# A change to a kernel

A Trainium2 kernel in raw Bass. Each change is traced through the code before it is run; then its result is given, and at the end why.

## The inputs

From the reference program:

~~~python
kernel_name = 'mk_xattn_ffn_d1_seqx_r8_38d9ca'
~~~

The reference program's inputs, by name, type and shape:

~~~text
x: float32 [8, 256, 256]
ctx_2048: float32 [8, 1601, 256]
L0_xattn_W_fc: float32 [256, 256]
L0_xattn_b_fc: float32 [256]
L0_xattn_W_q: float32 [256, 256]
L0_xattn_b_q: float32 [256]
L0_xattn_W_k: float32 [256, 256]
L0_xattn_b_k: float32 [256]
L0_xattn_W_v: float32 [256, 256, 1, 1]
L0_xattn_b_v: float32 [256]
L0_ffn_gate_w: float32 [256, 8]
L0_ffn_base_gate_up: float32 [256, 1024]
L0_ffn_base_down: float32 [512, 256]
L0_ffn_expert_gate_up: float32 [8, 256, 1024]
L0_ffn_expert_down: float32 [8, 512, 256]
~~~

## The kernel

This version passes the check below. Parts that the changes do not touch are left out, as marked.

~~~python
from contextlib import ExitStack
import concourse.bass as bass
from concourse import mybir
F32 = mybir.dt.float32
F32R = mybir.dt.float32r
ALU = mybir.AluOpType
ACT = mybir.ActivationFunctionType
AX = mybir.AxisListType
P = 128
B = 8
NQ = 256
NK = 1601
D = 256
KC = D // P
H = 16
DH = D // H
PAIRS = H // 2
EPS = 1e-5
QT = NQ // P
KT = -(-NK // P)
VS = DH + 1
VW = H * VS + 32 - VS
CHUNKS = [(0, NQ)] + [(o, 256) for o in range(0, NK - 65, 256)] + [(NK - 66, 66)]
NCH = len(CHUNKS)
RANGES = [(0, 402), (402, 400), (802, 400), (NK - 400, 400)]
# ... lines 26 to 64 stand in the diff
    return c, k0 - CHUNKS[c][0], min(P, NK - k0)
def setup(nc, t, x, weights, w_q, b_v):
    with ExitStack() as tmp:
        wraw = tmp.enter_context(nc.sbuf_tensor("wraw", [P, 3, KC, D], F32))
        xall = tmp.enter_context(nc.sbuf_tensor("xall", [P, B * QT, D], F32))
        stats = tmp.enter_context(nc.sbuf_tensor("stats", [P, B * QT, 6], F32))
        mv = tmp.enter_context(nc.sbuf_tensor("mv", [P, B * QT, 2], F32))
        half = tmp.enter_context(nc.sbuf_tensor("half", [P, B * QT], F32))
        vare = tmp.enter_context(nc.sbuf_tensor("vare", [P, B * QT], F32))
        w_in = [tmp.enter_context(nc.semaphore(f"w_in{i}")) for i in range(3)]
        x_all_in = tmp.enter_context(nc.semaphore("x_all_in"))
        small_in = tmp.enter_context(nc.semaphore("small_in"))
        w_hi_done = tmp.enter_context(nc.semaphore("w_hi_done"))
        w_lo_done = tmp.enter_context(nc.semaphore("w_lo_done"))
        stats_done = tmp.enter_context(nc.semaphore("stats_done"))
        var_done = tmp.enter_context(nc.semaphore("var_done"))
        rstd_done = tmp.enter_context(nc.semaphore("rstd_done"))
        set_done = tmp.enter_context(nc.semaphore("set_done"))
        ones_done = tmp.enter_context(nc.semaphore("ones_done"))
        with nc.Block() as block:
            @block.sync
            def _(sp):
                sp.dma_start(xall[:, :, :], x.rearrange("b (t p) d -> p (b t) d", p=P)).then_inc(x_all_in, 16)
                for i, w in enumerate(weights):
                    sp.dma_start(wraw[:, i, :, :], w.rearrange("(c p) n -> p c n", p=P)).then_inc(w_in[i], 16)
                for i, bias in enumerate(t.bias_in):
                    sp.dma_start(t.bias[:, i, :], bias.rearrange("(c p) -> p c", p=P),
                                 allow_slow_non_contiguous=True).then_inc(small_in, 16)
                sp.dma_start(t.bv[:, :], b_v.partition_broadcast(P)).then_inc(small_in, 16)
                sp.dma_start(t.wq[:, :, :], w_q.rearrange("(c p) n -> p c n", p=P)).then_inc(small_in, 16)
                sp.wait_ge(small_in, 16 * (len(t.bias_in) + 2))
            @block.gpsimd
            def _(pool):
                pool.memset(t.ident[:, :], 0.0).then_inc(set_done, 1)
                pool.memset(half[:, :], -0.5).then_inc(set_done, 1)
                pool.wait_ge(set_done, 1)
                pool.affine_select(out=t.ident[:, :], in_=t.ident[:, :], compare_op=ALU.not_equal, fill=1.0,
                                   base=0, pattern=[[-1, P]], channel_multiplier=1).then_inc(set_done, 1)
                for par in range(2):
                    pool.wait_ge(set_done, 3 + 3 * par)
                    pool.memset(t.qst[par][:, :, :].bitcast(F32), 0.0).then_inc(set_done, 1)
                    pool.wait_ge(set_done, 4 + 3 * par)
                    pool.memset(t.kst[par][96:97, :, :].bitcast(F32), 1.0).then_inc(set_done, 1)
                    pool.wait_ge(set_done, 5 + 3 * par)
                    pool.memset(t.v[par][:, :, :], 1.0).then_inc(set_done, 1)
                pool.wait_ge(var_done, 1)
                pool.wait_ge(set_done, 2)
                pool.tensor_tensor(t.rstd[:, :], vare[:, :], half[:, :], ALU.pow).then_inc(rstd_done, 1)
                pool.wait_ge(rstd_done, 1)
                pool.wait_ge(set_done, 9)
            @block.vector
            def _(dve):
                dve.wait_ge(x_all_in, 16)
                for i in range(B * QT):
                    dve.bn_stats(stats[:, i, :], xall[:, i, :]).then_inc(stats_done, 1)
                dve.wait_ge(stats_done, B * QT)
                for i in range(B * QT):
                    dve.bn_aggr(mv[:, i, :], stats[:, i, :]).then_inc(stats_done, 1)
                dve.wait_ge(stats_done, 2 * B * QT)
                dve.tensor_scalar(vare[:, :], mv[:, :, 1], EPS, None, ALU.add).then_inc(var_done, 1)
                dve.tensor_copy(t.mean[:, :], mv[:, :, 0]).then_inc(var_done, 1)
                for i in range(3):
                    dve.wait_ge(w_hi_done, i + 1)
                    dve.tensor_tensor(t.wlo[:, i, :, :], wraw[:, i, :, :], t.whi[:, i, :, :].bitcast(F32),
                                      ALU.subtract).then_inc(w_lo_done, 1)
                dve.wait_ge(w_lo_done, 3)
                dve.wait_ge(var_done, 2)
            @block.scalar
            def _(act):
                for i in range(3):
                    act.wait_ge(w_in[i], 16)
                    act.activation(t.whi[:, i, :, :], wraw[:, i, :, :], ACT.Copy).then_inc(w_hi_done, 1)
def attention(nc, t, x, ctx_t, x1):
    with ExitStack() as ctx:
        def sb(name, shape, dt):
            return ctx.enter_context(nc.sbuf_tensor(name, shape, dt))
        def sem(name):
            return ctx.enter_context(nc.semaphore(name))
        raw = sb("raw", [P, KC, 256], F32)
        chi = sb("chi", [P, KC, 256], F32R)
        clo = sb("clo", [P, KC, 256], F32R)
        fc = sb("fc", [P, KC, 256], F32)
        fhi = sb("fhi", [P, KC, 256], F32R)
        flo = sb("flo", [P, KC, 256], F32R)
        phi = sb("phi", [P, KC, 256], F32R)
        plo = sb("plo", [P, KC, 256], F32R)
        xn = fc
        res = [sb(f"res{i}", [P, QT, D], F32) for i in range(2)]
        prob = [sb(f"prob{i}", [P, 4 * NQ], F32) for i in range(2)]
        accsb = sb("accsb", [P, NQ], F32)
        att = accsb[:, 0:P].rearrange("p (q j d) -> p q j d", q=QT, d=DH)
        rec = sb("rec", [P, QT, 4], F32)
        mx = sb("mx", [P, HQ, len(RANGES)], F32)
# ... lines 158 to 167 stand in the diff
        xb_done = sem("xb_done")
        hi_c = sem("hi_c")
        lo_c = sem("lo_c")
        hi_f = sem("hi_f")
        lo_f = sem("lo_f")
        phi_done = sem("phi_done")
# ... lines 174 to 207 stand in the diff
                                          fc[:, k, q * P:(q + 1) * P], t.ident[:, :])
            elif kind == "proj" and c == 0:
                for m in range(KC):
                    for k in range(KC):
                        mm = pe.matmul(bank[:, m * 256:m * 256 + NQ], t.wq[:, k, m * P:(m + 1) * P], fc[:, k, :],
                                       start=(k == 0), stop=(k == KC - 1))
            elif kind in ("fc", "proj"):
                w = CHUNKS[c][1]
                if kind == "fc":
                    pe.wait_ge(lo_c, NCH * b + c + 1)
                    wi, hi, lo = 0, chi, clo
                else:
                    pe.wait_ge(lo_f, (NCH - 1) * b + c)
                    wi, hi, lo = 1, fhi, flo
                for m in range(KC):
                    i = 0
                    for k in range(KC):
                        for wt, mov in ((t.whi, hi), (t.whi, lo), (t.wlo, hi)):
                            mm = pe.matmul(bank[:, m * 256:m * 256 + w], wt[:, wi, k, m * P:(m + 1) * P],
                                           mov[:, k, 0:w], start=(i == 0), stop=(i == 3 * KC - 1))
                            i += 1
            elif kind == "val":
                pe.wait_ge(lo_f, (NCH - 1) * b + c)
                tiles = [kt for kt in range(KT) if key_tile(kt)[0] == c]
                for j, kt in enumerate(tiles):
                    _, o, rows = key_tile(kt)
                    i = 0
                    for k in range(KC):
                        for a, wt in ((fhi, t.whi), (fhi, t.wlo), (flo, t.whi)):
                            mm = pe.matmul(bank[0:rows, j * D:(j + 1) * D], a[:, k, o:o + rows],
                                           wt[:, 2, k, :], start=(i == 0), stop=(i == 3 * KC - 1))
                            i += 1
            elif kind == "score":
                r, hq = divmod(c, HQ)
                if hq == 0:
# ... lines 243 to 251 stand in the diff
            mm.then_inc(side_full, 1)
        def act_load(act, b, c):
            o, w = CHUNKS[c]
            act.wait_ge(lo_c, NCH * b + c)
            act.dma_start(raw[:, :, 0:w], ctx_t[b].rearrange("(k p) n -> p k n", p=P)[:, :, o:o + w])\
               .then_inc(raw_in, 16)
# ... lines 258 to 295 stand in the diff
                w = CHUNKS[c][1]
                after(act, stack_in, b * STACK_SUM[NCH] + STACK_SUM[c], first and c == 0)
                for m in range(KC):
                    op = act.activation(phi[:, m, 0:w], bank[:, m * 256:m * 256 + w], ACT.Identity,
                                        bias=t.bias[:, 1 if c == 0 else 2, m:m + 1])
                op.then_inc(phi_done, 1)
                if 0 < c < NCH - 3:
                    act_load(act, b, c + 3)
            elif kind == "val":
                tiles = [kt for kt in range(KT) if key_tile(kt)[0] == c]
                rows = key_tile(tiles[0])[2]
                k = len(tiles)
# ... lines 308 to 344 stand in the diff
                mean, rstd = t.mean[:, bass.ds(QT * b + q, 1)], t.rstd[:, bass.ds(QT * b + q, 1)]
                dve.tensor_scalar(xn[:, q, :], res[par][:, q, :], mean, rstd, ALU.subtract, ALU.mult).then_inc(xn_done, 1)
        def pool_side(pool, b, par, first):
            def low_chunk(c):
                w = CHUNKS[c][1]
                pool.wait_ge(hi_c, NCH * b + c + 1)
                pool.tensor_tensor(clo[:, :, 0:w], raw[:, :, 0:w], chi[:, :, 0:w].bitcast(F32),
                                   ALU.subtract).then_inc(lo_c, 1)
            def low_fc(c):
                w = CHUNKS[c][1]
                pool.wait_ge(hi_f, (NCH - 1) * b + c)
                pool.tensor_tensor(flo[:, :, 0:w], fc[:, :, 0:w], fhi[:, :, 0:w].bitcast(F32),
                                   ALU.subtract).then_inc(lo_f, 1)
            pool.wait_ge(xn_done, QT * (b + 1))
            for q in range(QT):
                op = pool.tensor_tensor(res[par][:, q, :], res[par][:, q, :], t.bv[:, :], ALU.add)
            op.then_inc(xb_done, 1)
            low_chunk(0)
            for c in range(NCH):
                if c + 1 < NCH:
                    low_chunk(c + 1)
                if c > 0:
                    low_fc(c)
# ... lines 368 to 393 stand in the diff
        def pe_scores(pe, b, par, s, first):
            g, kt = divmod(s, KT)
            rows = key_tile(kt)[2]
            if s == 0:
                pe.wait_ge(row_in, 16 * (b + 1))
            after(pe, exp_done, STEPS * b + s - 1, first and s < 2)
            for i in range(2):
                mm = pe.matmul(st[s % 2][0:rows, i * 2 * NQ:(i + 1) * 2 * NQ],
                               t.kst[par][0:97, 2 * g + i, kt * P:kt * P + rows],
                               t.qst[par][0:97, 2 * g + i, :], start=True, stop=True)
            mm.then_inc(st_full, 1)
        def pe_values(pe, b, par, s, first):
            g, kt = divmod(s, KT)
# ... lines 407 to 438 stand in the diff
        def sp_store(sp, b, par):
            sp.wait_ge(x1_ready, GROUPS * (b + 1))
            sp.dma_start(x1[b].rearrange("(t p) d -> p t d", p=P), res[par][:, :, :]).then_inc(x1_out, 16)
        def batches(eng, body):
            body(0, 0, True, False)
            with eng.Fori(0, B // 2 - 1) as i:
# ... lines 445 to 460 stand in the diff
            def _(pool):
                pool_side(pool, 0, 0, True)
                with pool.Fori(0, B // 2 - 1) as i:
                    pool_side(pool, 2 * i + 1, 1, False)
                    pool_side(pool, 2 * i + 2, 0, False)
                pool_side(pool, B - 1, 1, False)
            @block.scalar
            def _(act):
                def body(b, par, first, last):
# ... lines 470 to 527 stand in the diff
FT = I // P
T = B * NQ // P
TW = 512
TC = B * NQ // TW
def ffn(nc, ident, x1, gate_w, gate_up, down, out):
    with ExitStack() as ctx:
        def sb(name, shape, dt):
            return ctx.enter_context(nc.sbuf_tensor(name, shape, dt))
        def sem(name):
            return ctx.enter_context(nc.semaphore(name))
        y = sb("y", [P, T, D], F32)
        stats = sb("stats2", [P, T, 6], F32)
        mv = sb("mv2", [P, T, 2], F32)
        vare = sb("vare2", [P, T], F32)
        half = sb("half2", [P, T], F32)
        rstd = sb("rstd2", [P, T], F32)
        xn = sb("xn2", [P, 2, D], F32)
        xnt = sb("xnt", [P, KC, T * P], F32)
        gw = sb("gw", [P, KC, E], F32)
        lt = sb("lt", [E, T * P], F32)
        top = sb("top", [P, T], F32)
        ex = sb("ex", [P, T, E], F32)
        pr = sb("pr", [P, T, E], F32)
        beats = sb("beats", [P, T, E, E], F32)
        rank = sb("rank", [P, T, E], F32)
        comb = sb("comb", [P, T, E + 1], F32)
        wgu = [sb(f"wgu{i}", [P, KC, 2 * I], F32) for i in range(2)]
        wdn = [sb(f"wdn{i}", [P, FT, D], F32) for i in range(2)]
        sil = [sb(f"sil{i}", [P, TW], F32) for i in range(2)]
        h = [sb(f"h{i}", [P, FT, TW], F32) for i in range(2)]
        pg = [ctx.enter_context(nc.psum_tensor(f"pg{i}", [P, TW], F32)) for i in range(2)]
        pu = [ctx.enter_context(nc.psum_tensor(f"pu{i}", [P, TW], F32)) for i in range(2)]
        py = [ctx.enter_context(nc.psum_tensor(f"py{i}", [P, D], F32)) for i in range(4)]
        y_in = sem("y_in")
        gw_in = sem("gw_in")
        w_in = [sem("ew_in0"), sem("ew_in1")]
        out_done = sem("out_done")
        st_done = sem("st_done")
        v_done = sem("v_done")
        half_done = sem("half_done")
        r_done = sem("r_done")
        n_done = sem("n_done")
        turned = sem("turned")
        xnt_done = sem("xnt_done")
        logit_full = sem("logit_full")
# ... lines 573 to 583 left out
        def after(eng, s, value, first):
            if not first:
                eng.wait_ge(s, value)
        def experts(eng, body):
            body(0, 0, True)
            body(1, 1, False)
            with eng.Fori(1, E // 2) as i:
# ... lines 591 to 593 left out
        with nc.Block() as block:
            @block.sync
            def _(sp):
                sp.dma_start(y[:, :, :], x1.rearrange("b (t p) d -> p (b t) d", p=P)).then_inc(y_in, 16)
                sp.dma_start(gw[:, :, :], gate_w.rearrange("(k p) e -> p k e", p=P)).then_inc(gw_in, 16)
                def load(e, par, first):
                    after(sp, y_full, T * (e - 1), first)
                    sp.dma_start(wgu[par][:, :, :], gate_up[e].rearrange("(k p) n -> p k n", p=P))\
                      .then_inc(w_in[par], 16)
                    sp.dma_start(wdn[par][:, :, :], down[e].rearrange("(k p) n -> p k n", p=P))\
# ... lines 604 to 606 left out
                with sp.Fori(1, E // 2) as i:
# ... lines 608 to 610 left out
                sp.wait_ge(y_done, (E + 1) * T)
                sp.dma_start(out.rearrange("b (t p) d -> p (b t) d", p=P), y[:, :, :]).then_inc(out_done, 16)
                sp.wait_ge(out_done, 16)
            @block.gpsimd
            def _(pool):
# ... lines 616 to 621 left out
            def _(dve):
# ... lines 623 to 634 left out
                dve.tensor_scalar(vare[:, :], mv[:, :, 1], EPS, None, ALU.add).then_inc(v_done, 1)
                dve.wait_ge(r_done, 1)
                for i in range(T):
                    if i >= 2:
                        dve.wait_ge(turned, i - 1)
                    dve.tensor_scalar(xn[:, i % 2, :], y[:, i, :], mv[:, i, 0:1], rstd[:, i:i + 1],
                                      ALU.subtract, ALU.mult).then_inc(n_done, 1)
# ... lines 642 to 644 left out
                dve.tensor_tensor(ex[:, :, :], logits, top[:, :].unsqueeze(2).broadcast_to([P, T, E]),
                                  ALU.subtract).then_inc(sub_done, 1)
                dve.wait_ge(exp_done, 1)
                link(dve.tensor_reduce(top[:, :], ex[:, :, :], AX.X, ALU.add))
                link(dve.reciprocal(top[:, :], top[:, :]))
                link(dve.tensor_tensor(pr[:, :, :], ex[:, :, :], top[:, :].unsqueeze(2).broadcast_to([P, T, E]),
                                       ALU.mult))
                for e in range(E):
                    if e > 0:
                        dve.tensor_tensor(beats[:, :, e, 0:e], pr[:, :, e:e + 1].broadcast_to([P, T, e]),
                                          pr[:, :, 0:e], ALU.is_gt)
                    op = dve.tensor_tensor(beats[:, :, e, e:E], pr[:, :, e:e + 1].broadcast_to([P, T, E - e]),
                                           pr[:, :, e:E], ALU.is_ge)
                link(op)
                link(dve.tensor_reduce(rank[:, :, :], beats[:, :, :, :].rearrange("p t a b -> p t b a"), AX.X,
                                       ALU.add))
                link(dve.scalar_tensor_tensor(comb[:, :, 0:E], in0=rank[:, :, :], scalar=2.5, in1=pr[:, :, :],
                                              op0=ALU.is_lt, op1=ALU.mult))
                link(dve.tensor_reduce(top[:, :], comb[:, :, 0:E], AX.X, ALU.add))
                link(dve.reciprocal(top[:, :], top[:, :]))
                link(dve.tensor_tensor(comb[:, :, 0:E], comb[:, :, 0:E],
                                       top[:, :].unsqueeze(2).broadcast_to([P, T, E]), ALU.mult))
                dve.wait_ge(half_done, 2)
                def body(e, par, first):
                    for c in range(TC):
                        n = TC * e + c
                        for f in range(FT):
                            dve.wait_ge(sil_done, FT * n + f + 1)
                            if f == 0:
                                after(dve, y_full, 4 * (n - 1), first and c < 2)
                            dve.tensor_tensor(h[c % 2][:, f, :], sil[f % 2][:, :], pu[f % 2][:, :],
                                              ALU.mult).then_inc(h_done, 1)
                        for q in range(4):
# ... lines 678 to 680 left out
                            dve.scalar_tensor_tensor(y[:, t, :], in0=py[q][:, :], scalar=w, in1=y[:, t, :],
                                                     op0=ALU.mult, op1=ALU.add).then_inc(y_done, 1)
                experts(dve, body)
            @block.scalar
            def _(act):
                for i in range(T):
                    act.wait_ge(turned, i + 1)
                    act.activation(xnt[:, :, i * P:(i + 1) * P],
                                   py[i % 4][:, :].rearrange("p (k q) -> p k q", k=KC), ACT.Copy)\
                       .then_inc(xnt_done, 1)
                for c in range(TC):
                    act.wait_ge(logit_full, c + 1)
                    act.activation(lt[:, c * TW:(c + 1) * TW], pu[c % 2][0:E, :], ACT.Copy).then_inc(lt_done, 1)
                act.wait_ge(sub_done, 1)
                act.activation(ex[:, :, :], ex[:, :, :], ACT.Exp).then_inc(exp_done, 1)
                def body(e, par, first):
                    for c in range(TC):
                        n = TC * e + c
                        for f in range(FT):
                            act.wait_ge(g_full, FT * n + f + 1)
                            after(act, h_done, FT * n + f - 1, first and c == 0 and f < 2)
# ... lines 702 to 704 left out
            def _(pe):
                for i in range(T):
# ... lines 707 to 709 left out
                    for k in range(KC):
                        mm = pe.transpose(py[i % 4][:, k * P:(k + 1) * P], xn[:, i % 2, k * P:(k + 1) * P],
                                          ident[:, :])
                    mm.then_inc(turned, 1)
                pe.wait_ge(gw_in, 16)
                pe.wait_ge(xnt_done, T)
                for c in range(TC):
                    if c >= 2:
                        pe.wait_ge(lt_done, c - 1)
                    for k in range(KC):
                        mm = pe.matmul(pu[c % 2][0:E, :], gw[:, k, :], xnt[:, k, c * TW:(c + 1) * TW],
                                       start=(k == 0), stop=(k == KC - 1))
                    mm.then_inc(logit_full, 1)
                pe.wait_ge(lt_done, TC)
                for i in range(T):
                    mm = pe.transpose(pg[0][:, i * E:(i + 1) * E], lt[:, i * P:(i + 1) * P], ident[0:E, 0:E])
                mm.then_inc(lt_turned, 1)
                pe.wait_ge(sub_done, 1)
                def body(e, par, first):
                    pe.wait_ge(w_in[par], 16 * (e + 2 - par))
                    for c in range(TC):
                        n = TC * e + c
                        for f in range(FT):
                            after(pe, h_done, FT * n + f - 1, first and c == 0 and f < 2)
                            for dst, o in ((pg[f % 2], f * P), (pu[f % 2], I + f * P)):
                                for k in range(KC):
                                    mm = pe.matmul(dst[:, :], wgu[par][:, k, o:o + P],
                                                   xnt[:, k, c * TW:(c + 1) * TW], start=(k == 0),
                                                   stop=(k == KC - 1))
                            mm.then_inc(g_full, 1)
                        pe.wait_ge(h_done, FT * (n + 1))
                        for q in range(4):
                            after(pe, y_done, 4 * (n - 1) + q + 1, first and c == 0)
                            for f in range(FT):
                                mm = pe.matmul(py[q][:, :], h[c % 2][:, f, q * P:(q + 1) * P], wdn[par][:, f, :],
                                               start=(f == 0), stop=(f == FT - 1))
                            mm.then_inc(y_full, 1)
# ... lines 747 to 749 left out
def attend(nc, x, ctx_t, w_fc, b_fc, w_q, b_q, w_k, b_k, w_v, b_v, x1, ident):
    with ExitStack() as ctx:
        def sb(name, shape, dt):
            return ctx.enter_context(nc.sbuf_tensor(name, shape, dt))
        t = Kept()
        t.kst = [sb(f"kst{i}", [P, PAIRS, NK], F32R) for i in range(2)]
        t.qst = [sb(f"qst{i}", [P, PAIRS, 2 * NQ], F32R) for i in range(2)]
        t.v = [sb(f"v{i}", [P, KT, VW], F32) for i in range(2)]
        t.whi = sb("whi", [P, 3, KC, D], F32R)
        t.wlo = sb("wlo", [P, 3, KC, D], F32R)
        t.wq = sb("wq", [P, KC, D], F32)
        t.bias = sb("bias", [P, 3, KC], F32)
        t.bias_in = [b_fc, b_q, b_k]
        t.bv = sb("bv", [P, D], F32)
        t.ident = ident
        t.mean = sb("mean", [P, B * QT], F32)
        t.rstd = sb("rstd", [P, B * QT], F32)
        setup(nc, t, x, [w_fc, w_k, w_v], w_q, b_v)
        attention(nc, t, x, ctx_t, x1)
def program(nc, x, ctx_t, w_fc, b_fc, w_q, b_q, w_k, b_k, w_v, b_v, gate_w, gate_up, down, out):
    x1 = nc.dram_tensor("x1", [B, NQ, D], F32).ap()
    with nc.sbuf_tensor("ident", [P, P], F32) as ident:
        attend(nc, x, ctx_t, w_fc, b_fc, w_q, b_q, w_k, b_k, w_v, b_v, x1, ident)
        ffn(nc, ident, x1, gate_w, gate_up, down, out)
def kernel(**inputs):
# ... lines 775 to 790 left out
    ins = [nc.dram_tensor(n, v.shape, mybir.dt.from_np(v.dtype), kind="ExternalInput").ap()
           for n, v in arrays.items()]
    out = nc.dram_tensor("out", (B, NQ, D), F32, kind="ExternalOutput").ap()
# ... lines 794 to 796 left out
~~~

## The check

Each version is built for the chip and then run in the instruction-level simulator with its race detector on. The run must end, and the outputs must be finite and agree with the reference within bounds. A version can fail by a data race, a semaphore race, a deadlock, NaN or inf, wrong values, a read of memory that it has not written, or a refusal by the build. The simulator fills memory that was never written with NaN and refuses most reads of bytes that still belong to an earlier tile. The race detector takes semaphore waits and drains, with what follows from them, as order. Queue order serves between TensorE's matmuls and transposes, except in the row-tile case below; on another engine it does not order a compute instruction's write after an earlier compute instruction's read, whatever the distance. It also counts as data races, when nothing orders them, two engines on one PSUM bank and 32-partition quadrant, reads included; two matmuls from different row tiles of one tiling mode into one bank and quadrant; and two Pool instructions in which different Q7 cores both read or both write the same 16 partitions, the cores being counted from each operand's start partition. A wait on an engine's compute instruction covers its earlier compute instructions. Most reads of SBUF or PSUM bytes last written under another tensor's name are refused, padding included.

## Change 1, to the kernel above

~~~diff
--- before.py
+++ after.py
@@ -26,39 +26,54 @@
 HQ = H * QT
 GROUPS = 4
 STEPS = GROUPS * KT
-CHUNK_RATE = 0.75
+CHUNK_RATE = 0.7
+MOST = 5
 def side_order():
-    chunk = [("turn", 0), ("fc", 0), ("resid", 0), ("proj", 0), ("fc", 1)]
+    chunk = [("turn", 0), ("turn", 1), ("fc", 0), ("resid", 0), ("proj", 0), ("fc", 1)]
     for c in range(2, NCH):
         chunk += [("fc", c), ("proj", c - 1), ("val", c - 1)]
     chunk += [("proj", NCH - 1), ("val", NCH - 1)]
     score = [("score", n) for n in range(len(RANGES) * HQ)]
     need = [next(c for c in range(1, NCH) if min(CHUNKS[c][0] + CHUNKS[c][1], NK) >= o + w) for o, w in RANGES]
-    steps = [[] for _ in range(STEPS)]
+    steps = [[] for _ in range(STEPS + 1)]
     done, nc_, ns_ = {}, 0, 0
     for s in range(STEPS - 3):
+        if s % KT == 2 and s > KT:
+            steps[s].append(("out", s // KT - 1))
         while nc_ < len(chunk) and nc_ <= s * CHUNK_RATE:
             steps[s].append(chunk[nc_])
             done[chunk[nc_]] = s
             nc_ += 1
-        left = STEPS - 4 - s
-        quota = -(-(len(score) - ns_) // max(left, 1)) if s >= 10 else 0
-        quota = min(quota, 5)
+        quota = min(-(-(len(score) - ns_) // (STEPS - 3 - s)), MOST) if s >= 10 else 0
         for _ in range(quota):
-            if ns_ < len(score) and s >= done.get(("proj", need[ns_ // HQ]), STEPS) + 3:
+            if ns_ < len(score) and s >= done.get(("proj", need[ns_ // HQ]), STEPS) + 4:
                 steps[s].append(score[ns_])
                 ns_ += 1
     assert nc_ == len(chunk) and ns_ == len(score), (nc_, ns_)
     steps[STEPS - 2].append(("turnmax", 0))
-    return steps
-SIDE = side_order()
+    steps[STEPS].append(("out", GROUPS - 1))
+    return steps, done["proj", NCH - 1] + 3
+SIDE, DUP_STEP = side_order()
 UNITS = [u for step in SIDE for u in step]
 NU = len(UNITS)
 UNIT_AT = {u: n for n, u in enumerate(UNITS)}
-assert NU % 2 == 0
-FIRST_UNIT = [sum(len(x) for x in SIDE[:s]) for s in range(STEPS + 1)]
-STACK_DMAS = {c: 24 if c == 0 else 12 for c in range(NCH)}
+BANKS = 3
+assert NU % BANKS == 0, NU
+FIRST_UNIT = [sum(len(x) for x in SIDE[:s]) for s in range(STEPS + 2)]
+LAST_DUP = FIRST_UNIT[DUP_STEP + 1] - 1
+STACK_DMAS = {c: 16 if c == 0 else 8 for c in range(NCH)}
 STACK_SUM = [16 * sum(STACK_DMAS[i] for i in range(c)) for c in range(NCH + 1)]
+def units_before(n, phase, bank=None):
+    def runs(u):
+        return phase == "beside" or (u[0] == "out") == (phase == "last")
+    return sum(runs(u) for i, u in enumerate(UNITS[:n]) if bank in (None, i % BANKS))
+def units_until(b, n, phase, bank=None):
+    if phase == "alone":
+        return units_before(n, phase, bank)
+    whole = NU if bank is None else NU // BANKS
+    return units_before(NU, "alone", bank) + whole * (b - 1) + units_before(n, phase, bank)
+def chunk_lead(c):
+    return max(CHUNKS[c - 1][0] + CHUNKS[c - 1][1] - CHUNKS[c][0], 0) if c > 1 else 0
 def key_tile(kt):
     k0 = kt * P
     c = min(1 + k0 // 256, NCH - 1)
@@ -158,10 +173,10 @@
         mxr = sb("mxr", [P, HQ], F32)
         mrow = sb("mrow", [HQ, P], F32R)
         st = [ctx.enter_context(nc.psum_tensor(f"st{i}", [P, 4 * NQ], F32)) for i in range(2)]
-        acc = [ctx.enter_context(nc.psum_tensor(f"acc{i}", [P, 512], F32)) for i in range(2)]
-        side = [ctx.enter_context(nc.psum_tensor(f"side{i}", [P, 512], F32)) for i in range(2)]
+        acc = ctx.enter_context(nc.psum_tensor("acc", [P, 512], F32))
+        side = [ctx.enter_context(nc.psum_tensor(f"side{i}", [P, 512], F32)) for i in range(BANKS)]
         side_full = sem("side_full")
-        side_free = [sem("side_free0"), sem("side_free1")]
+        side_free = [sem(f"side_free{i}") for i in range(BANKS)]
         raw_in = sem("raw_in")
         x_in = sem("x_in")
         xn_done = sem("xn_done")
@@ -174,34 +189,32 @@
         stack_in = sem("stack_in")
         row_in = sem("row_in")
         mx_done = sem("mx_done")
+        dup_done = sem("dup_done")
         st_full = sem("st_full")
         exp_done = sem("exp_done")
         pv_done = sem("pv_done")
         acc_out = sem("acc_out")
-        ot_full = sem("ot_full")
         rec_done = sem("rec_done")
-        norm_done = sem("norm_done")
         x1_ready = sem("x1_ready")
         x1_out = sem("x1_out")
         def after(eng, s, value, first):
             if not first:
                 eng.wait_ge(s, value)
-        def unit_full(eng, b, n):
-            eng.wait_ge(side_full, b * NU + n + 1)
-        def unit_out(eng, b, n):
-            eng.wait_ge(side_free[n % 2], b * (NU // 2) + n // 2 + 1)
-        def pe_unit(pe, b, par, n, first):
+        def unit_full(eng, b, n, phase):
+            eng.wait_ge(side_full, units_until(b, n, phase) + 1)
+        def unit_out(eng, b, n, phase):
+            eng.wait_ge(side_free[n % BANKS], units_until(b, n, phase, n % BANKS) + 1)
+        def pe_unit(pe, b, par, n, phase):
             kind, c = UNITS[n]
-            bank = side[n % 2]
-            after(pe, side_free[n % 2], b * (NU // 2) + n // 2, first and n < 2)
+            bank = side[n % BANKS]
+            after(pe, side_free[n % BANKS], units_until(b, n, phase, n % BANKS), phase == "alone" and
+                  units_before(n, phase, n % BANKS) == 0)
             if kind == "turn":
                 pe.wait_ge(xn_done, QT * b + QT)
-                for k in range(KC):
-                    for q in range(QT):
-                        mm = pe.transpose(bank[:, (k * QT + q) * P:(k * QT + q + 1) * P],
-                                          xn[:, q, k * P:(k + 1) * P], t.ident[:, :])
+                for q in range(QT):
+                    mm = pe.transpose(bank[:, q * P:(q + 1) * P], xn[:, q, c * P:(c + 1) * P], t.ident[:, :])
             elif kind == "resid":
-                unit_out(pe, b, UNIT_AT["fc", 0])
+                unit_out(pe, b, UNIT_AT["fc", 0], phase)
                 for q in range(QT):
                     for k in range(KC):
                         mm = pe.transpose(bank[:, q * D + k * P:q * D + (k + 1) * P],
@@ -243,9 +256,14 @@
                     o, w = RANGES[r]
                     last = next(i for i in range(1, NCH) if min(CHUNKS[i][0] + CHUNKS[i][1], NK) >= o + w)
                     pe.wait_ge(stack_in, b * STACK_SUM[NCH] + STACK_SUM[last + 1])
+                    pe.wait_ge(dup_done, NCH * b + last + 1)
                 o, w = RANGES[r]
                 mm = pe.matmul(bank[:, 0:w], t.qst[par][0:96, hq // 4, (hq % 4) * P:(hq % 4 + 1) * P],
                                t.kst[par][0:96, hq // 4, o:o + w], start=True, stop=True)
+            elif kind == "out":
+                pe.wait_ge(acc_out, GROUPS * (b - 1) + c + 1)
+                for q in range(QT):
+                    mm = pe.transpose(bank[:, q * P:(q + 1) * P], accsb[:, q * P:(q + 1) * P], t.ident[:, :])
             else:
                 pe.wait_ge(mx_done, b + 1)
                 mm = pe.transpose(bank[0:HQ, 0:P], mxr[:, :], t.ident[:, :])
@@ -258,38 +276,40 @@
         def act_chunk_high(act, c):
             w = CHUNKS[c][1]
             act.activation(chi[:, :, 0:w], raw[:, :, 0:w], ACT.Copy).then_inc(hi_c, 1)
-        def act_fc_high(act, b, c):
+        def act_fc_high(act, b, c, phase):
             w = CHUNKS[c][1]
-            unit_out(act, b, UNIT_AT["fc", c])
+            unit_out(act, b, UNIT_AT["fc", c], phase)
             act.activation(fhi[:, :, 0:w], fc[:, :, 0:w], ACT.Copy).then_inc(hi_f, 1)
-        def act_unit(act, b, par, n, first):
+        def act_unit(act, b, par, n, phase):
             kind, c = UNITS[n]
-            bank = side[n % 2]
-            if kind in ("resid", "score"):
+            bank, free = side[n % BANKS], side_free[n % BANKS]
+            first = phase == "alone"
+            if kind in ("resid", "score", "out"):
                 return
-            unit_full(act, b, n)
+            unit_full(act, b, n, phase)
             if kind == "turn":
                 after(act, lo_c, NCH * b, first)
-                act.activation(raw[:, :, :], bank[:, :].rearrange("p (k q) -> p k q", k=KC),
-                               ACT.Copy).then_inc(side_free[n % 2], 1)
-                unit_out(act, b, n)
-                act_chunk_high(act, 0)
-                act_load(act, b, 1)
+                act.activation(raw[:, c, :], bank[:, 0:NQ], ACT.Copy).then_inc(free, 1)
+                if c == KC - 1:
+                    for k in range(KC):
+                        unit_out(act, b, UNIT_AT["turn", k], phase)
+                    act_chunk_high(act, 0)
+                    act_load(act, b, 1)
             elif kind == "fc":
                 w = CHUNKS[c][1]
                 if c == 1:
-                    unit_full(act, b, UNIT_AT["proj", 0])
+                    unit_full(act, b, UNIT_AT["proj", 0], phase)
                 else:
                     after(act, lo_f, (NCH - 1) * b + max(c - 1, 0), first and c == 0)
                 for m in range(KC):
                     op = act.activation(fc[:, m, 0:w], bank[:, m * 256:m * 256 + w], ACT.Relu,
                                         bias=t.bias[:, 0, m:m + 1])
-                op.then_inc(side_free[n % 2], 1)
+                op.then_inc(free, 1)
                 if c + 1 < NCH:
                     act.wait_ge(raw_in, 16 * ((NCH - 1) * b + c + 1))
                     act_chunk_high(act, c + 1)
                 if c == 1:
-                    act_fc_high(act, b, 1)
+                    act_fc_high(act, b, 1, phase)
                 if c < 2:
                     act_load(act, b, c + 2)
             elif kind == "proj":
@@ -308,37 +328,53 @@
                 dst = t.v[par][0:rows, tiles[0]:tiles[0] + k, 0:H * VS].rearrange("p k (h s) -> p k h s", s=VS)
                 act.activation(dst[:, :, :, 0:DH],
                                bank[0:rows, 0:k * D].rearrange("p (k h s) -> p k h s", k=k, s=DH),
-                               ACT.Copy).then_inc(side_free[n % 2], 1)
+                               ACT.Copy).then_inc(free, 1)
                 if c + 1 < NCH:
-                    act_fc_high(act, b, c + 1)
+                    act_fc_high(act, b, c + 1, phase)
             else:
                 after(act, row_in, 16 * b, first)
-                act.activation(mrow[:, :], bank[0:HQ, 0:P], ACT.Copy, scale=-1.0).then_inc(side_free[n % 2], 1)
-        def dve_unit(dve, b, par, n):
+                act.activation(mrow[:, :], bank[0:HQ, 0:P], ACT.Copy, scale=-1.0).then_inc(free, 1)
+        def dve_dup(dve, b, par, c):
+            dve.wait_ge(stack_in, b * STACK_SUM[NCH] + STACK_SUM[c + 1])
+            if c == 0:
+                src, dst = t.qst[par][0:32, :, :], t.qst[par][32:64, :, :]
+            else:
+                o, w = CHUNKS[c]
+                lead = chunk_lead(c)
+                src, dst = t.kst[par][0:32, :, o + lead:o + w], t.kst[par][64:96, :, o + lead:o + w]
+            dve.tensor_copy(dst, src.bitcast(F32)).then_inc(dup_done, 1)
+        def dve_unit(dve, b, par, n, phase):
             kind, c = UNITS[n]
-            bank = side[n % 2]
+            bank, free = side[n % BANKS], side_free[n % BANKS]
             if kind == "resid":
-                unit_full(dve, b, n)
+                unit_full(dve, b, n, phase)
                 dve.wait_ge(xb_done, b + 1)
                 dve.tensor_tensor(res[par][:, :, :], bank[:, :].rearrange("p (q d) -> p q d", q=QT),
-                                  res[par][:, :, :], ALU.add).then_inc(side_free[n % 2], 1)
+                                  res[par][:, :, :], ALU.add).then_inc(free, 1)
             elif kind == "proj":
                 w = CHUNKS[c][1]
+                if c > 0:
+                    dve_dup(dve, b, par, c - 1)
                 dve.wait_ge(phi_done, NCH * b + c + 1)
                 for m in range(KC):
                     op = dve.scalar_tensor_tensor(plo[:, m, 0:w], in0=bank[:, m * 256:m * 256 + w],
                                                   scalar=t.bias[:, 1 if c == 0 else 2, m:m + 1],
                                                   in1=phi[:, m, 0:w].bitcast(F32), op0=ALU.add, op1=ALU.subtract)
-                op.then_inc(side_free[n % 2], 1)
+                op.then_inc(free, 1)
             elif kind == "score":
                 r, hq = divmod(c, HQ)
-                unit_full(dve, b, n)
+                unit_full(dve, b, n, phase)
                 dve.tensor_reduce(mx[:, hq, r:r + 1], bank[:, 0:RANGES[r][1]], AX.X, ALU.max)\
-                   .then_inc(side_free[n % 2], 1)
+                   .then_inc(free, 1)
                 if c == len(RANGES) * HQ - 1:
-                    unit_out(dve, b, n)
-                    unit_out(dve, b, n - 1)
+                    unit_out(dve, b, n, phase)
+                    for k in range(1, BANKS):
+                        unit_out(dve, b, n - k, phase)
                     dve.tensor_reduce(mxr[:, :], mx[:, :, :], AX.X, ALU.max).then_inc(mx_done, 1)
+            elif kind == "out":
+                dve_normalise(dve, b, 1 - par, n, phase)
+            if n == LAST_DUP and phase != "last":
+                dve_dup(dve, b, par, NCH - 1)
         def dve_normalise_input(dve, b, par):
             dve.wait_ge(x_in, 16 * (b + 1))
             for q in range(QT):
@@ -368,26 +404,26 @@
         def sp_load_x(sp, b, par, first):
             after(sp, x1_out, 16 * (b - 1), first)
             sp.dma_start(res[par][:, :, :], x[b].rearrange("(t p) d -> p t d", p=P)).then_inc(x_in, 16)
-        def sp_side(sp, b, par):
+        def sp_side(sp, b, par, phase):
             for c in range(NCH):
-                sp_stack(sp, b, par, c)
-            unit_out(sp, b, UNIT_AT["turnmax", 0])
+                sp_stack(sp, b, par, c, phase)
+            unit_out(sp, b, UNIT_AT["turnmax", 0], phase)
             sp.dma_start(t.qst[par][96:97, :, :].rearrange("p a n -> p (a n)").bitcast(F32),
                          mrow[:, :].bitcast(F32)).then_inc(row_in, 16)
-        def sp_stack(sp, b, par, c):
-            unit_out(sp, b, UNIT_AT["proj", c])
-            for g in range(3):
+        def sp_stack(sp, b, par, c, phase):
+            sp.wait_ge(phi_done, NCH * b + c + 1)
+            for part, g in ((phi, 0), (plo, 2 if c == 0 else 1)):
+                if part is plo:
+                    unit_out(sp, b, UNIT_AT["proj", c], phase)
                 for p in range(4):
                     if c == 0:
-                        part = (phi, phi, plo)[g]
                         for j in range(2):
                             dst = t.qst[par][32 * g + 16 * j:32 * g + 16 * j + 16, p::4, j * NQ:(j + 1) * NQ]
                             src = part[32 * p + 16 * j:32 * p + 16 * j + 16, :, 0:NQ]
                             sp.dma_start(dst.bitcast(F32), src.bitcast(F32)).then_inc(stack_in, 16)
                     else:
                         o, w = CHUNKS[c]
-                        lead = max(CHUNKS[c - 1][0] + CHUNKS[c - 1][1] - o, 0) if c > 1 else 0
-                        part = (phi, plo, phi)[g]
+                        lead = chunk_lead(c)
                         dst = t.kst[par][32 * g:32 * g + 32, p::4, o + lead:o + w]
                         src = part[32 * p:32 * p + 32, :, lead:w]
                         sp.dma_start(dst.bitcast(F32), src.bitcast(F32)).then_inc(stack_in, 16)
@@ -407,32 +443,25 @@
             rows = key_tile(kt)[2]
             pe.wait_ge(exp_done, STEPS * b + s + 1)
             if kt == 0:
-                after(pe, norm_done, GROUPS * b + g - 1, first and g < 2)
+                after(pe, acc_out, GROUPS * b + g, first and g == 0)
             for j in range(4):
                 h = 4 * g + j
-                mm = pe.matmul(acc[g % 2][32 * j:32 * j + 32, 0:NQ], t.v[par][0:rows, kt, VS * h:VS * h + 32],
+                mm = pe.matmul(acc[32 * j:32 * j + 32, 0:NQ], t.v[par][0:rows, kt, VS * h:VS * h + 32],
                                prob[s % 2][0:rows, j * NQ:(j + 1) * NQ], start=(kt == 0), stop=(kt == KT - 1))
             mm.then_inc(pv_done, 1)
-        def pe_turn_out(pe, b, g):
-            pe.wait_ge(acc_out, GROUPS * b + g + 1)
-            for q in range(QT):
-                mm = pe.transpose(acc[g % 2][:, NQ + q * P:NQ + (q + 1) * P], accsb[:, q * P:(q + 1) * P],
-                                  t.ident[:, :])
-            mm.then_inc(ot_full, 1)
         def dve_acc_out(dve, b, g, first):
             dve.wait_ge(pv_done, STEPS * b + KT * (g + 1))
-            after(dve, ot_full, GROUPS * b + g, first and g == 0)
             after(dve, x1_ready, GROUPS * b + g, first and g == 0)
-            dve.tensor_copy(accsb[:, :], acc[g % 2][:, 0:NQ]).then_inc(acc_out, 1)
-        def dve_normalise(dve, b, par, g):
-            dve.wait_ge(ot_full, GROUPS * b + g + 1)
-            o = acc[g % 2][:, NQ:2 * NQ].rearrange("p (q j s) -> p q j s", q=QT, s=32)
+            dve.tensor_copy(accsb[:, :], acc[:, 0:NQ]).then_inc(acc_out, 1)
+        def dve_normalise(dve, b, par, n, phase):
+            g = UNITS[n][1]
+            unit_full(dve, b, n, phase)
+            o = side[n % BANKS][:, 0:NQ].rearrange("p (q j s) -> p q j s", q=QT, s=32)
             dve.reciprocal(rec[:, :, :], o[:, :, :, DH]).then_inc(rec_done, 1)
-            dve.wait_ge(rec_done, GROUPS * b + g + 1)
-            dve.tensor_tensor(att, o[:, :, :, 0:DH],
-                              rec[:, :, :].unsqueeze(3).broadcast_to([P, QT, 4, DH]),
-                              ALU.mult).then_inc(norm_done, 1)
-            dve.wait_ge(norm_done, GROUPS * b + g + 1)
+            dve.wait_ge(rec_done, GROUPS * (b - 1) + g + 1)
+            dve.tensor_tensor(att, o[:, :, :, 0:DH], rec[:, :, :].unsqueeze(3).broadcast_to([P, QT, 4, DH]),
+                              ALU.mult).then_inc(side_free[n % BANKS], 1)
+            unit_out(dve, b, n, phase)
             r = res[par][:, :, g * 4 * DH:(g + 1) * 4 * DH]
             dve.tensor_tensor(r, r, att.rearrange("p q j s -> p q (j s)"), ALU.add)\
                .then_inc(x1_ready, 1)
@@ -445,16 +474,21 @@
                 body(2 * i + 1, 1, False, False)
                 body(2 * i + 2, 0, False, False)
             body(B - 1, 1, False, True)
+        def phase_of(last):
+            return "last" if last else "beside"
+        def units_of(s, last):
+            return [n for n in range(FIRST_UNIT[s], FIRST_UNIT[s + 1]) if not last or UNITS[n][0] == "out"]
+        ALONE = [n for n in range(NU) if UNITS[n][0] != "out"]
         with nc.Block() as block:
             @block.sync
             def _(sp):
                 def body(b, par, first, last):
                     if not last:
                         sp_load_x(sp, b + 1, 1 - par, first)
-                        sp_side(sp, b + 1, 1 - par)
+                        sp_side(sp, b + 1, 1 - par, "beside")
                     sp_store(sp, b, par)
                 sp_load_x(sp, 0, 0, True)
-                sp_side(sp, 0, 0)
+                sp_side(sp, 0, 0, "alone")
                 batches(sp, body)
                 sp.wait_ge(x1_out, 16 * B)
             @block.gpsimd
@@ -470,58 +504,47 @@
                     for s in range(STEPS):
                         rows = key_tile(s % KT)[2]
                         act.wait_ge(st_full, STEPS * b + s + 1)
-                        if not (first and s < 2):
-                            act.wait_ge(pv_done, STEPS * b + s - 1)
+                        after(act, pv_done, STEPS * b + s - 1, first and s < 2)
                         act.activation(prob[s % 2][0:rows, :], st[s % 2][0:rows, :], ACT.Exp,
                                        scale=float(DH) ** -0.5).then_inc(exp_done, 1)
-                        if not last:
-                            for n in range(FIRST_UNIT[s], FIRST_UNIT[s + 1]):
-                                act_unit(act, b + 1, 1 - par, n, False)
-                for n in range(NU):
-                    act_unit(act, 0, 0, n, True)
+                        for n in units_of(s, last):
+                            act_unit(act, b + 1, 1 - par, n, phase_of(last))
+                for n in ALONE:
+                    act_unit(act, 0, 0, n, "alone")
                 batches(act, body)
             @block.vector
             def _(dve):
                 def body(b, par, first, last):
                     if not last:
                         dve_normalise_input(dve, b + 1, 1 - par)
-                    for s in range(STEPS):
+                    for s in range(STEPS + 1):
                         g, kt = divmod(s, KT)
-                        if kt == 1 and g > 0:
+                        if s == STEPS:
+                            dve_acc_out(dve, b, GROUPS - 1, first)
+                        elif kt == 1 and g > 0:
                             dve_acc_out(dve, b, g - 1, first)
-                        if kt == 3 and g > 0:
-                            dve_normalise(dve, b, par, g - 1)
-                        if not last:
-                            for n in range(FIRST_UNIT[s], FIRST_UNIT[s + 1]):
-                                dve_unit(dve, b + 1, 1 - par, n)
-                    dve_acc_out(dve, b, GROUPS - 1, first)
-                    dve_normalise(dve, b, par, GROUPS - 1)
+                        for n in units_of(s, last):
+                            dve_unit(dve, b + 1, 1 - par, n, phase_of(last))
                 dve_normalise_input(dve, 0, 0)
-                for n in range(NU):
-                    dve_unit(dve, 0, 0, n)
+                for n in ALONE:
+                    dve_unit(dve, 0, 0, n, "alone")
                 batches(dve, body)
             @block.tensor
             def _(pe):
                 def body(b, par, first, last):
-                    for s in range(STEPS):
-                        g, kt = divmod(s, KT)
-                        pe_scores(pe, b, par, s, first)
-                        lo, hi = FIRST_UNIT[s], FIRST_UNIT[s + 1]
-                        mid = (lo + hi) // 2
-                        if not last:
-                            for n in range(lo, mid):
-                                pe_unit(pe, b + 1, 1 - par, n, False)
+                    for s in range(STEPS + 1):
+                        if s < STEPS:
+                            pe_scores(pe, b, par, s, first)
+                        units = units_of(s, last)
+                        before = len(units) // 2
+                        for n in units[:before]:
+                            pe_unit(pe, b + 1, 1 - par, n, phase_of(last))
                         if s > 0:
                             pe_values(pe, b, par, s - 1, first)
-                        if kt == 2 and g > 0:
-                            pe_turn_out(pe, b, g - 1)
-                        if not last:
-                            for n in range(mid, hi):
-                                pe_unit(pe, b + 1, 1 - par, n, False)
-                    pe_values(pe, b, par, STEPS - 1, first)
-                    pe_turn_out(pe, b, GROUPS - 1)
-                for n in range(NU):
-                    pe_unit(pe, 0, 0, n, True)
+                        for n in units[before:]:
+                            pe_unit(pe, b + 1, 1 - par, n, phase_of(last))
+                for n in ALONE:
+                    pe_unit(pe, 0, 0, n, "alone")
                 batches(pe, body)
 I = 512
 E = 8
~~~

### Trace

1. Hunks in order.
 - Scheduler: `CHUNK_RATE = 0.7`; "turn" split in two; "out" units added; score guard `+ 4`; `DUP_STEP`, `LAST_DUP`; `BANKS = 3`; `STACK_DMAS` 16/8; helpers `units_before`, `units_until`, `chunk_lead`.
 - PSUM: one `acc`, three `side`; three `side_free`; new `dup_done`; `ot_full` and `norm_done` dropped.
 - `pe_unit`: phase argument, per-half turn, `dup_done` wait in "score", new "out".
 - `act_unit`: per-half turn into `raw[:, c, :]`, phases.
 - `dve_unit`: `dve_dup` at the head of "proj" for chunk c-1 and after unit `LAST_DUP`; "out" normalises.
 - SP: `sp_stack` issues phi DMAs after `phi_done`, plo DMAs after the bank is freed; the third group is left to `dve_dup`.
 - `pe_values`, `dve_acc_out`, `dve_normalise`: single `acc`, `acc_out` waits.
 - Engine bodies: `units_of`, `ALONE`, step STEPS added.

2. Constants. NCH = 8: chunk 0, then 1..6 at 0, 256, 512, 768, 1024, 1280, and 7 at (1535, 66). KT = 13, STEPS = 52, HQ = 32, 128 scores. The chunk list has 6 + 18 + 2 = 26 units; "out" gives s = 15, 28, 41 and 52, so 4; turnmax 1. NU = 159 = 3 * 53, so the assert holds. PSUM: `st` takes 2 * 2 banks, `acc` 1, `side` 3, which is 8 of 8.

3. Do the per-bank counts agree? A unit raises `side_full` once and `side_free[n % 3]` once: turn, fc, val, turnmax on ACT; resid, proj, score, out on DVE. In "alone" the wait counts non-"out" units of that bank below n. In "beside" it adds the alone total plus 53 * (b-1). In "last" b = 8 gives 53 * 7, the seven beside batches. The counts agree, and PE reuses a bank only after the earlier count, so increments from two engines stay ordered.

4. Can `stack_in >= ... STACK_SUM[c + 1]` be met by chunk c+1's DMAs while one of chunk c is outstanding? SP issues chunk c+1 after `phi_done`, and ACT writes that phi after `stack_in` reached STACK_SUM[c+1] (`after(act, stack_in, b * STACK_SUM[NCH] + STACK_SUM[c], ...)` with c+1 there). All of chunk c has landed by then. Counts: chunk 0 is 2 parts * 4 * 2 = 16, others 2 * 4 = 8. Closed; this also covers overwriting `phi` and `plo`.

5. Does the duplicate give the former layout? Formerly q was (phi, phi, plo), k (phi, plo, phi). Now q phi goes to rows 0-31 and plo to 64-95, with a copy 0:32 to 32:64; k phi 0-31, plo 32-63, copy 0:32 to 64:96. The same. The q copy also reads zeros that Pool's memset of `t.qst` wrote. One SBUF input, so the Trainium skill's rule on two inputs in different quadrants does not arise. Values agree.

6. Schedule by hand. Chunk index k lands at the smallest s with 0.7 * s >= k. Indices: proj 1..6 are 7, 10, 13, 16, 19, 22, and proj 7 is 24. Steps: proj2 at 15 (10/0.7 = 14.29), proj3 at 19 (18.57), proj4 at 23 (22.86), proj5 at 28 (0.7 * 27 = 18.9 < 19), proj6 at 32, proj7 at 35. `need` for the ranges ending 402, 802, 1202, 1601 is 2, 4, 5, 7. With `+ 4` the ranges open at steps 19, 27, 32, 39.

7. Scores. From s = 19 the quota is ceil(128/30) = 5, and it stays 5 through s = 24: 30 scores. s = 25 adds two and stops at 32, since range 1 is closed until 27. s = 26 adds none. s = 27: ceil(96/22) = 5, so scores 32..36 enter step 27, behind that step's chunk unit, fc6 (index 18, 0.7 * 27 = 18.9). From there 5 per step to 72 at s = 34, then 4 per step to 128 at s = 48. The assert holds. `DUP_STEP` is 38, whose last unit is score 87, so `LAST_DUP` is not an "out" unit and runs in "alone" too.

8. Is every duplicate made before the score that needs it? Range 0: `last` = 2, so PE waits for `dup_done` 3, i.e. dup 2, made at proj3 in step 19. Chunk units are appended before scores in a step, so proj3 precedes score 0. Closed. Range 2: dup 5 is made at proj6 in step 32, and score 64 is in step 33 (62 done after 32). Closed. Range 3: dup 7 follows score 87, and score 96 is in step 41. Closed.

9. Range 1 remains. `last` is 4, as chunk 4 ends at 1024 >= 802. In the alone phase, b = 0, PE at score 32 meets `pe.wait_ge(dup_done, NCH * b + last + 1)`, the value 5. Increments come only from `dve_dup`. `dve_dup(dve, b, par, c - 1)` has run at proj1..proj4 for chunks 0..3: value 4. Chunk 4's copy sits at proj5, which is in step 28.

10. Could DVE reach proj5 without score 32? DVE runs `for n in ALONE: dve_unit(dve, 0, 0, n, "alone")` in unit order. Step 27's scores precede step 28's proj5. At score 32 DVE executes `unit_full(dve, b, n, phase)`, waiting for a `side_full` that PE raises only after that score's matmul. PE stands on `dup_done >= 5` ahead of that matmul. DVE never reaches proj5, `dup_done` stays 4. The `dve_dup` in proj5 precedes its `phi_done` wait, but that does not help, since the block is one unit earlier. A cycle PE -> DVE -> PE, with no other engine incrementing either semaphore. The gap between proj4 and proj5 is 5 steps while the guard allows 4; for proj2/proj3 and proj5/proj6 it is 4, which explains why only this range fails.

11. Remaining places. `acc`: `pe_values` of kt 0 waits `acc_out >= 4b+g`; DVE copies group 0 at s = 14 before its units, needing `pv_done` 13, which PE gives in its step 13, before that wait? At PE step s, `pe_values(s-1)` runs, so step index 12 is issued in PE step 13 and the wait of index 13 comes in step 14. Ordered. `accsb` is rewritten after `x1_ready`; "out" reads it after `acc_out`. These hold, though the run never gets there.

12. Could something earlier fail? Before score 32 the turn halves, fc 0 (which waits for both through `chi`), the stack and dups 0..3 were ordered above: phi and plo by `stack_in`, kst columns disjoint by chunk. `raw[:, c, :]` is written by the two turns and `act_chunk_high` waits both `unit_out`. No race, unwritten read or illegal operand shows there. The cycle of steps 9 and 10 holds on every schedule, in the first prologue batch. The forecast is a deadlock, PE waiting on `dup_done` 5 and DVE on `side_full` for score 32.

Verdict before the run: it deadlocks (chance of passing: 3 in 100).

### Result

The version deadlocked.

~~~text
DeadlockException: Deadlock detected!
simulate(): machine quiescent with 29 timeline(s) still parked — deadlock:
  core 0 I-220: parked on SemWait { wait: SyncWait { sync_type: semaphore, id: 124, ant_name: Some("phi_done"), wait_mode: sem_ge_imm, wait_value: Some(6), wait_reg: None }, receive_overhead_ns: 0 }
  core 0 I-2669: parked on SemWait { wait: SyncWait { sync_type: semaphore, id: 112, ant_name: Some("side_full"), wait_mode: sem_ge_imm, wait_value: Some(52), wait_reg: None }, receive_overhead_ns: 7 }
  core 0 I-4968: parked on SemWait { wait: SyncWait { sync_type: semaphore, id: 128, ant_name: Some("dup_done"), wait_mode: sem_ge_imm, wait_value: Some(5), wait_reg: None }, receive_overhead_ns: 29 }
[cut]
~~~

## Trying a fix

Steps 9 and 10 found this: `dup_done` 5 is PE before score 32, `side_full` 52 is DVE at that score (19 chunk units, 32 scores, plus 1), and `phi_done` 6 is SP waiting for chunk 5. Score 32 must follow proj 5, so the guard becomes 5.

~~~diff
--- before.py
+++ after.py
@@ -47,5 +47,5 @@
         quota = min(-(-(len(score) - ns_) // (STEPS - 3 - s)), MOST) if s >= 10 else 0
         for _ in range(quota):
-            if ns_ < len(score) and s >= done.get(("proj", need[ns_ // HQ]), STEPS) + 4:
+            if ns_ < len(score) and s >= done.get(("proj", need[ns_ // HQ]), STEPS) + 5:
                 steps[s].append(score[ns_])
                 ns_ += 1
~~~

The ranges now open at steps 20, 28, 33 and 40. Step 28 appends proj 5 before score 32, so DVE makes the fifth copy first. The count risk is small: 32 scores by step 26, 62 by 33, 92 by 39, 128 at 48; NU stays 159 and `LAST_DUP` becomes score 86, ahead of score 96. A race hidden in the later batches, which never ran, is the remaining risk; the waits read for them close. Chance of passing: 88 in 100.

The patched version passed the check.

The pass confirms that opening range 1 at step 28, behind proj 5, ends the deadlock, and with it the later batches ran; it was not run on a chip. The patch cures the fault. It also opens ranges 0, 2 and 3 one step later, which their copies did not need. By itself, without the delay that the quota adds, the 5 is enough only while the last copy that a range needs is queued at most five steps after the projection the guard counts from: at the same line nothing ties a range to the unit that makes its last copy.

## Why change 1 failed

The rule that decides the case: PE waits for a copy that DVE makes at a later unit, so that unit has to stand ahead of the first score that needs the copy. The guard `s >= done.get(("proj", need[ns_ // HQ]), STEPS) + 4` counts from the projection of the range's last chunk, while `dve_dup(dve, b, par, c - 1)` queues the copy at the next one.

The rule comes from the code and the message. Before the change all three copies were made by DMA and a score waited for its keys only on `stack_in`, so it did not depend on a later DVE unit. A chip would hang too (not run): the Trainium skill's page on debugging hangs names unsatisfiable semaphore waits as a cause.

The trace in hindsight. The forecast of a deadlock was right; steps 9 and 10 decided it.

Step 7 is false in "behind that step's chunk unit, fc6": index 18 satisfies 18 <= 0.7 * 26 = 18.2, so fc 6 sits in step 26 and step 27 has no chunk unit. Step 10 is false in "the block is one unit earlier": scores 32 to 36 all precede proj 5, so score 32 is five executed units earlier. Neither changes the cycle.

The deadlock itself showed nothing beyond the prologue. The patched version ran all batches and passed, which agrees with the order that step 11 reads for `acc` and `accsb`.

To carry over. When a copy is moved onto an in-order engine and queued at a later work item, check for every consumer in the generated order that the item making the copy precedes any item on which that same engine waits for the consumer.
